# A change to a kernel

A Trainium2 kernel in raw Bass. Each change is traced through the code before it is run; then its result is given, and at the end why.

## The inputs

From the reference program:

~~~python
kernel_name = 'mk_conv_seq_d1_conv_nchw256_a8ae09'
_drawn_inputs = setup_inputs
def setup_inputs(seed: int = 0):
    np.random.seed(seed)
    _w = jnp.asarray
    def _rec_inputs():
        import jax
        import jax.numpy as jnp
        _gk = jax.random.key(seed)
        x = -0.000125 + 0.9999 * jax.random.normal(jax.random.fold_in(_gk, 1), (8, 256, 128, 128), jnp.float32)
        return x
    x = _rec_inputs()
    def _L0_conv_setup():
        import jax, jax.numpy as jnp
        import numpy as np
        M = 7
        EPS = 1e-08
        def _aniso_kernels(params):
            theta = jnp.arctan2(params[:, 0], params[:, 1]) / 2.0 + jnp.pi / 2.0
            lam1 = jnp.exp(params[:, 2])
            lam2 = 1.0 / (lam1 + EPS)
            lin = jnp.linspace(-(M // 2), M // 2, M, dtype=params.dtype)
            yy, xx = jnp.meshgrid(lin, lin, indexing='ij')
            cos_t = jnp.cos(theta)[:, None, None]
            sin_t = jnp.sin(theta)[:, None, None]
            x_rot = xx * cos_t + yy * sin_t
            y_rot = -xx * sin_t + yy * cos_t
            k = jnp.exp(-(x_rot ** 2 / (2.0 * lam1[:, None, None] ** 2) + y_rot ** 2 / (2.0 * lam2[:, None, None] ** 2)))
            return k / (k.sum(axis=(1, 2), keepdims=True) + EPS)
        key = jax.random.key(seed)
        ks = jax.random.split(key, 6)
        B, C, H, W = (8, 256, 128, 128)
        return {'x': jax.random.normal(ks[0], (B, C, H, W), dtype=jnp.float32), 'w1': jax.random.normal(ks[1], (M * M, 32), dtype=jnp.float32) * 0.1, 'b1': jnp.zeros((32,), dtype=jnp.float32), 'w2': jax.random.normal(ks[2], (32, 3), dtype=jnp.float32) * 0.1, 'b2': jnp.zeros((3,), dtype=jnp.float32), 'wr': jax.random.normal(ks[3], (256, 256), dtype=jnp.float32) * (1.0 / 16.0)}
    _L0_conv_all = _L0_conv_setup()
    _L0_conv_in = {k: v for k, v in _L0_conv_all.items() if k in ('w1', 'b1', 'w2', 'b2', 'wr', )}
    del _L0_conv_all
    return {
        "x": x,
        "L0_conv_w1": _L0_conv_in["w1"],
        "L0_conv_b1": _L0_conv_in["b1"],
        "L0_conv_w2": _L0_conv_in["w2"],
        "L0_conv_b2": _L0_conv_in["b2"],
        "L0_conv_wr": _L0_conv_in["wr"],
    }
def setup_inputs(seed=0):
    import zlib
    import numpy as np
    out = dict(_drawn_inputs(seed))
    spreads = {'L0_conv_b1': (0.0, 0.324), 'L0_conv_b2': (0.0, 0.1)}
    factors = {'L0_conv_w1': 4.141}
    for name, (base, spread) in spreads.items():
        noise = np.random.default_rng([zlib.crc32(name.encode()), seed]).standard_normal(out[name].shape)
        drawn = base * np.exp(spread * noise) if base else spread * noise
        out[name] = jnp.asarray(drawn.astype(out[name].dtype))
    for name, factor in factors.items():
        out[name] = (out[name] * factor).astype(out[name].dtype)
    return out
~~~

## The kernel

This version passes the check below. Parts that the changes do not touch are left out, as marked.

~~~python
from contextlib import ExitStack
import numpy as np
import concourse.bass as bass
from concourse import mybir
F32 = mybir.dt.float32
ALU = mybir.AluOpType
ACT = mybir.ActivationFunctionType
AX = mybir.AxisListType
P = 128
NB, C, H, W = 8, 256, 128, 128
KS = 7
R = 3
EPS = 1e-8
TH = 2.0 * np.pi / 128
CH = C // P
NR = 7
FG = C // 32
ROWS = 4
TILES = H // ROWS
UNITS = TILES // 2
TOTAL = NB * TILES
SLOTS = 4 * UNITS
XS = 3
ZS = 5
RS = 16
CN = 32
OG = 16
GI = C // OG
CENTRE_PAIRS = 25
GLAG = 2
EARLY = 4
FRONT_PLACE = [[0, 1, 2, 3, 4, 5, 0, 1], [4, 5, 0, 1, 4, 5, 0, 1]]
def front_place(b, g):
    return FRONT_PLACE[b][g] if b < 2 else g % 2
def front_loads(b, g):
    return 1 + sum(front_place(bb, gg) == front_place(b, g) for bb in range(b + 1) for gg in range(FG)
                   if (bb, gg) < (b, g))
def place_before(b, g):
    k = b * FG + g
    for i in range(k - 1, -1, -1):
        if front_place(*divmod(i, FG)) == front_place(b, g):
            return divmod(i, FG)
TERMS = [(0, 1, 0, 1, 1), (0, -1, 1, 1, 2), (0, 1, 0, 2, 3), (0, -1, 1, 2, 4), (0, 1, 0, 3, 5), (0, -1, 1, 3, 6),
         (1, 1, 0, 1, 0), (1, 2, 0, 2, 1), (1, -2, 1, 2, 2), (1, 2, 0, 3, 3), (1, -2, 1, 3, 4),
# ... lines 45 to 48 left out
SCALES = [-1, 1, -2, 2]
def term_rounds():
    rounds, left = [], list(TERMS)
    while left:
        seen, now = set(), []
        for t in list(left):
            if t[0] not in seen:
                seen.add(t[0])
                now.append(t)
                left.remove(t)
        rounds.append(now)
    return rounds
ROUNDS = term_rounds()
AT_SPEC, AT_FREQ, AT_HID, AT_PAR, AT_EPS, AT_EPST, AT_TAB, AT_WKN, AT_KN, AT_KAP = 3, 4, 9, 12, 19, 20, 24, 28, 29, 32
AT_BT = {0: 0, 5: 1, 8: 2, 11: 3}
AT_BM = {1: 0, 6: 1, 10: 2, 14: 3}
AT_INIT = {34: 0, 38: 1, 42: 2, 46: 3}
AT_RAW = {15: 0, 23: 1, 27: 2, 35: 3, 39: 4, 47: 5, 55: 6, 59: 7}
AT_TURN = {17: 0, 26: 1, 30: 2, 36: 3, 40: 4, 48: 5, 56: 6, 60: 7}
LOAD_SLOTS = [0, 2, 4, 6, 8, 10, 12, 14, 16, 18, 20, 22, 24, 25, 26, 28, 29, 30, 31, 33, 36, 38, 40, 42, 43, 44, 46, 48,
              49, 50, 52, 53]
AT_LOAD = {s: divmod(i, 4) for i, s in enumerate(LOAD_SLOTS)}
TERM_SLOTS = [25, 26, 27, 27, 27, 28, 29, 30, 31, 31, 31, 32, 33, 35, 35, 35, 36, 37, 39, 39, 39, 40, 41, 43]
AT_ROUND = {s: [i for i, at in enumerate(TERM_SLOTS) if at == s] for s in TERM_SLOTS}
FLAT = [t for now in ROUNDS for t in now]
AT_PAD = {47: 0, 49: 1, 52: 2, 56: 3}
AT_GT = {49: 0, 50: 1, 53: 2, 57: 3}
AT_TOTAL, AT_MAG, AT_CENTRE, AT_RAD, AT_HALF, AT_LAM, AT_EXPO, AT_EXP, AT_NORM, AT_CMAP = 5, 6, 7, 15, 16, 18, 19, 21, 22, 23
FIRST_RAW = {8: 0, 11: 1, 14: 2, 17: 3, 20: 4, 22: 5, 25: 6, 30: 7}
FIRST_TURN = {12: 0, 14: 1, 17: 2, 20: 3, 22: 4, 24: 5, 27: 6, 33: 7}
FIRST_MIX = {13: 0, 16: 1, 19: 2, 21: 3}
def a_order():
    items = []
    for p in range(-1, NB - 1):
        q, f = p + 1, p + 2
        for s in range(SLOTS):
            for at, name in ((AT_SPEC, "spec"), (AT_FREQ, "freq"), (AT_HID, "hid"), (AT_PAR, "par"), (AT_EPS, "eps"),
                             (AT_EPST, "epst"), (AT_TAB, "tab"), (AT_WKN, "wkn"), (AT_KN, "kn"), (AT_KAP, "kap")):
                if s == at:
                    items.append((name, q, 0))
            for at, name in ((AT_BT, "bt"), (AT_BM, "bm"), (AT_INIT, "init"), (AT_GT, "gt")):
                if s in at:
                    items.append((name, q, at[s]))
            for at, name in ((AT_RAW, "raw"), (AT_TURN, "turn")):
                if s in at and 2 <= f < NB:
                    items.append((name, f, at[s]))
    return {item: i for i, item in enumerate(items)}
def waves(sign):
    n = np.arange(P)
    s = np.where(n % 2 == 1, float(sign), 1.0)
    cols = [s]
    for q in range(1, R + 1):
        cols += [s * np.cos(TH * q * n), s * np.sin(TH * q * n)]
    return np.stack(cols, 1)
def wrapped():
    v = np.zeros((KS, NR, NR), complex)
    def wave(q, s):
        u = np.zeros(NR, complex)
        if q == 0:
            u[0] = 1
        else:
            u[2 * abs(q) - 1] = 1
            u[2 * abs(q)] = s * 1j * np.sign(q)
        return u
    for j in range(-R, R + 1):
        for q in range(-R, R + 1):
            src = q + j
            if -R <= src <= R and ((j > 0 and q < 0 <= src) or (j < 0 and q >= 0 > src)):
                v[j + R] += np.outer(wave(q, 1), wave(src, -1)) / P
    return v
CORNER_PAIRS = [(a, b) for a in range(R + 1, KS) for b in range(KS)]
GAMMA_ORDER = np.arange(C).reshape(4, 4, 4, 4).transpose(0, 2, 1, 3).reshape(C)
def tables():
# ... lines 122 to 158 left out
    for a, (ca, sa) in enumerate(zip(cosines, sines)):
# ... lines 160 to 162 left out
        freq[place(sa, 0) + (im + 6 + 7 * a,)] = 1
        for b, (cb, sb) in enumerate(zip(cosines, sines)):
            for side, at in ((1, 7 + 7 * a + b), (-1, 5 + 7 * a - b)):
                freq[place(ca, cb) + (at,)] += 1
                freq[place(sa, sb) + (at,)] -= side
                freq[place(ca, sb) + (im + at,)] += 1
                freq[place(sa, cb) + (im + at,)] += side
    f32 = lambda a: np.ascontiguousarray(a.astype(np.float32))
    return {
        "proj": f32(proj), "waves_m": f32(waves_m), "gather": f32(gather), "freq": f32(freq), "trig": f32(trig),
        "grid": f32(np.stack([xx, yy], 1)), "corner": f32(corner), "ident": f32(np.eye(P)),
        "fold": f32(fold), "spread_m": f32(spread_m),
        "expand": f32(expand.reshape(P, P)),
        "comb": f32(comb.reshape(P, H // CN, CN * 4)),
    }
def build(nc, xn_d, xc_d, xm_d, w1a, w1b, b1, w2, b2, wrt, wrg, tab, out):
    with ExitStack() as ctx:
        def sb(name, shape, dt=F32):
            return ctx.enter_context(nc.sbuf_tensor(name, shape, dt))
        def sem(name):
            return ctx.enter_context(nc.semaphore(name))
        res = sb("res", [P, RS, ROWS, C])
        zs = sb("zs", [P, ZS, ROWS, C])
        xc = sb("xc", [P, XS, CH, ROWS * P])
        xn = sb("xn", [P, 2, 4, 8, P])
        turned = sb("turned", [P, GI, P])
        gd = sb("gd", [P, NR, C])
        bmix = sb("bmix", [P, 8 * C])
        beta = sb("beta", [P, 2 * NR, C])
        raw = sb("raw", [P, 512])
        kn8 = sb("kn8", [P, 2, H, 8])
        dsb = sb("dsb", [P, 2, 512])
# ... lines 195 to 208 left out
        wrg_sb = sb("wrg_sb", [P, CH, C])
# ... lines 210 to 230 left out
        corner_terms = gd[0:49, :, :].rearrange("p r o -> p (r o)")[:, 0:len(CORNER_PAIRS) * 49]\
            .rearrange("p (i f) -> p i f", f=49)
        places = [xn[:, 0, :, :, :], xn[:, 1, :, :, :]]
        places += [res[:, 4 * k:4 * k + 4, :, :].rearrange("p t n o -> p t (n o)").rearrange("p t (c m) -> p t c m", m=P)
                   for k in range(4)]
        ps = ctx.enter_context(nc.psum_tensor("ps", [P, 8, 512], F32))
        A = 7
        D = 6
        first_in = sem("first_in")
        const_in = sem("const_in")
        const_set = sem("const_set")
        xn_in = [sem(f"xn_in{i}") for i in range(6)]
        pre_mm, pre_sb, pre_turn, pre_beta = sem("pre_mm"), sem("pre_sb"), sem("pre_turn"), sem("pre_beta")
        xc_in = [sem(f"xc_in{i}") for i in range(XS)]
        xm_in = [sem(f"xm_in{i}") for i in range(RS)]
        stored = [sem(f"stored{i}") for i in range(RS)]
        a_mm, a_read = sem("a_mm"), sem("a_read")
        z_mm, z_sb = sem("z_mm"), sem("z_sb")
        d_mm, d_sb = sem("d_mm"), sem("d_sb")
        q_mm, y_set = sem("q_mm"), sem("y_set")
        gam_mm, gam_add = sem("gam_mm"), sem("gam_add")
        r_add = sem("r_add")
        sq_set, power_set, mag_set, cen_set = sem("sq_set"), sem("power_set"), sem("mag_set"), sem("cen_set")
        hid_set = sem("hid_set")
        rsq_set, rad_set, hsq_set = sem("rsq_set"), sem("rad_set"), sem("hsq_set")
        half_set, lam_set = sem("half_set"), sem("lam_set")
        expo_set, exp_set, kern_set = sem("expo_set"), sem("exp_set"), sem("kern_set")
        tab_set, cmap_set = sem("tab_set"), sem("cmap_set")
        gamma_done, pad_set = sem("gamma_done"), sem("pad_set")
        dve_step = sem("dve_step")
        first_consts = [(proj, tab["proj"]), (ident, tab["ident"])]
        consts = [(waves_m, tab["waves_m"]), (gather, tab["gather"]), (freq, tab["freq"]), (trig, tab["trig"]), (grid, tab["grid"]),
                  (corner, tab["corner"]), (fold, tab["fold"]),
                  (spread_m, tab["spread_m"]), (expand, tab["expand"]), (comb, tab["comb"]),
                  (wrt_sb, wrt), (wrg_sb, wrg), (w1a_sb, w1a), (w1b_sb, w1b), (b1_sb, b1), (w2_sb, w2), (b2_sb, b2)]
        CONST_READY = 16 * len(consts)
        MEMSETS = 5
        at_a = a_order()
        def front_used(engine, b, g):
            if b < 2:
                engine.wait_ge(pre_mm, b * FG + g + 1)
            else:
                engine.wait_ge(a_mm, at_a["raw", b, g] + 1)
        def gam_before(u):
            return min(4 * (u + GLAG), GI * 4 * NB)
        block_ctx = ctx.enter_context(nc.Block())
        @block_ctx.sync
        def _(sp):
            def load_piece(b, g, i):
                if i == 0 and place_before(b, g):
                    front_used(sp, *place_before(b, g))
                at, c = front_place(b, g), 32 * g + 8 * i
                sp.dma_start(places[at][:, i, :, :], xn_d[b, :, c:c + 8, :]).then_inc(xn_in[at], 16)
            def load_front(b, g):
                for i in range(4):
                    load_piece(b, g, i)
            def load_mix(t):
                if t >= XS:
                    sp.wait_ge(z_mm, 2 * (t - XS) + 2)
                sp.dma_start(xc[:, t % XS, :, :], xc_d[t // TILES, t % TILES]).then_inc(xc_in[t % XS], 16)
            def load_res(t):
                if t >= RS:
                    sp.wait_ge(stored[t % RS], 16 * (t // RS))
                elif t % 4 == 0:
                    front_used(sp, *[divmod(k, FG) for k in range(2 * FG)
                                     if front_place(*divmod(k, FG)) == 2 + t // 4][-1])
                n = ROWS * (t % TILES)
                sp.dma_start(res[:, t % RS, :, :], xm_d[t // TILES, :, n:n + ROWS, :]).then_inc(xm_in[t % RS], 16)
            for dst, src in first_consts:
                sp.dma_start(dst[:], src).then_inc(first_in, 16)
# ... lines 301 to 324 left out
        def _(pool):
            for t in range(TOTAL):
                pool.wait_ge(y_set, 4 * (t + 1))
                pool.wait_ge(gam_add, GI * (t // 8 + 1))
                v = res[:, t % RS, :, :]
                nc.gpsimd.tensor_tensor(v, v, zs[:, t % ZS, :, :], ALU.add).then_inc(r_add, 1)
                pool.wait_ge(r_add, t + 1)
                n = ROWS * (t % TILES)
                pool.dma_start(out[t // TILES, :, n:n + ROWS, :], v).then_inc(stored[t % RS], 16)
            for s in range(RS):
                pool.wait_ge(stored[s], 16 * (TOTAL // RS))
        @block_ctx.tensor
        def _(pe):
            mm = nc.tensor.matmul
            tr = nc.tensor.transpose
            def bank_free(name, b, i=0):
                n = at_a[name, b, i]
                if n:
                    pe.wait_ge(a_read, n)
            def front_project(b, g):
                pe.wait_ge(xn_in[front_place(b, g)], 64 * front_loads(b, g))
                bank_free("raw", b, g)
                for a in range(2):
                    for j in range(4):
                        last = mm(ps[32 * j:32 * j + 32, A, :], proj[:, a, :], xn[:, g % 2, :, 2 * j + a, :],
                                  start=(a == 0), stop=(a == 1))
                last.then_inc(a_mm, 1)
            def first_project(b, g):
                k = b * FG + g
                pe.wait_ge(xn_in[front_place(b, g)], 64 * front_loads(b, g))
                if k >= 2:
                    pe.wait_ge(pre_sb, k - 1)
                for a in range(2):
                    for j in range(4):
                        last = mm(ps[32 * j:32 * j + 32, 4 + k % 2, :], proj[:, a, :],
                                  places[front_place(b, g)][:, :, 2 * j + a, :], start=(a == 0), stop=(a == 1))
                last.then_inc(pre_mm, 1)
            def first_turn(b, g):
                k = b * FG + g
                pe.wait_ge(pre_sb, k + 1)
                if k >= 2:
                    pe.wait_ge(pre_beta, k - 1)
                for i in range(4):
                    last = tr(ps[:, 2 + k % 2, P * i:P * (i + 1)], dsb[:, k % 2, P * i:P * (i + 1)], ident[:])
                last.then_inc(pre_turn, 1)
            def front_turn(b, g):
                bank_free("turn", b, g)
                for i in range(4):
                    last = tr(ps[:, A, P * i:P * (i + 1)], raw[:, P * i:P * (i + 1)], ident[:])
                last.then_inc(a_mm, 1)
            def mix(t, pair):
                if pair == 0:
                    pe.wait_ge(xc_in[t % XS], 16 * (t // XS + 1))
                if t >= 1:
                    pe.wait_ge(z_sb, 2 * t - 1 + pair)
                for i in range(2):
                    n = 2 * pair + i
                    for h in range(CH):
                        last = mm(ps[:, pair, C * i:C * (i + 1)], xc[:, t % XS, h, P * n:P * (n + 1)],
                                  wrt_sb[:, h, :], start=(h == 0), stop=(h == CH - 1))
                last.then_inc(z_mm, 1)
            def clear_delta():
                zeros = kn8[:, 0, 0:64, :].rearrange("p n s -> p (n s)")
                mm(ps[:, D, :], zeros[:, 0:P], zeros, start=True, stop=True)
            def project(u):
                b, first = divmod(8 * u, H)
                pe.wait_ge(z_sb, 4 * u + 4)
                if u >= 1:
                    pe.wait_ge(d_sb, u)
                for e in range(2):
                    for j in range(4):
                        last = mm(ps[32 * j:32 * j + 8, D, C * e:C * (e + 1)], kn8[:, b % 2, first + 4 * e + j, :],
                                  zs[:, (2 * u + e) % ZS, j, :], start=True, stop=True)
                last.then_inc(d_mm, 1)
            def spread(u):
                pe.wait_ge(d_sb, u + 1)
                pe.wait_ge(gam_add, gam_before(u + 1))
                if u >= 1:
                    pe.wait_ge(y_set, 8 * u)
                for e in range(2):
                    for j in range(4):
                        last = mm(ps[:, 2 + j, C * e:C * (e + 1)], expand[32 * j:32 * j + 8, :],
                                  dsb[32 * j:32 * j + 8, u % 2, C * e:C * (e + 1)], start=True, stop=True)
                last.then_inc(q_mm, 1)
            def gamma_spread(u):
# ... lines 410 to 413 left out
                if u >= 1:
                    pe.wait_ge(y_set, 8 * u)
                if u == -GLAG:
                    pe.wait_ge(pre_beta, 2 * FG)
                pe.wait_ge(a_read, at_a["gt", b, v] + 1)
                if gam_before(u) > 0:
                    pe.wait_ge(gam_add, gam_before(u))
                for i in range(4):
                    for j in range(4):
                        rows = slice(32 * j, 32 * j + 32)
                        tile = ps[:, 2 + j, :].rearrange("p (n o) -> p n o", o=OG)
                        last = mm(tile[:, :, 4 * i:4 * i + 4], turned[rows, 4 * v + i, :], comb[rows, ci, :],
                                  start=True, stop=True)
                last.then_inc(gam_mm, 1)
            def slot(p, s):
                q, f = p + 1, p + 2
                if q < NB:
                    chain(q, s)
                if f == 1:
                    if s in FIRST_RAW:
                        first_project(f, FIRST_RAW[s])
                    if s in FIRST_TURN:
                        first_turn(f, FIRST_TURN[s])
                    if s in FIRST_MIX:
                        mix(FIRST_MIX[s], 0)
                        mix(FIRST_MIX[s], 1)
                elif f < NB:
                    if s in AT_RAW:
                        front_project(f, AT_RAW[s])
                    if s in AT_TURN:
                        front_turn(f, AT_TURN[s])
            def chain(q, s):
                if s == AT_SPEC:
                    bank_free("spec", q)
                    for j in range(4):
                        last = mm(ps[32 * j:32 * j + 32, A, :], waves_m[:, 0, :],
                                  beta[:, 2 * j:2 * j + 2, :].rearrange("p r o -> p (r o)"), start=True, stop=True)
                    last.then_inc(a_mm, 1)
                if s == AT_FREQ:
                    bank_free("freq", q)
                    for r in range(2):
                        last = mm(ps[0:32 + CENTRE_PAIRS, A, 0:C], freq[:, r, :], raw[:, C * r:C * (r + 1)],
                                  start=(r == 0), stop=(r == 1))
                    last.then_inc(a_mm, 1)
                if s in AT_BT:
                    i = AT_BT[s]
                    bank_free("bt", q, i)
                    for r in range(2 * i, min(2 * i + 2, NR)):
                        for h in range(CH):
                            at = P * (2 * (r % 2) + h)
                            last = tr(ps[:, A, at:at + P], beta[:, NR + r, P * h:P * (h + 1)], ident[:])
                    last.then_inc(a_mm, 1)
                if s in AT_BM:
                    i = AT_BM[s]
                    bank_free("bm", q, i)
                    for r in range(2 * i, min(2 * i + 2, NR)):
                        for h in range(CH):
                            at = P * (2 * (r % 2) + h)
                            last = mm(ps[:, A, C * (r % 2):C * (r % 2 + 1)], raw[:, at:at + P], wrg_sb[:, h, :],
                                      start=(h == 0), stop=(h == CH - 1))
                    last.then_inc(a_mm, 1)
                if s == AT_HID:
                    bank_free("hid", q)
                    pe.wait_ge(cen_set, q + 1)
                    mm(ps[0:32, A, 0:1], w1a_sb[:], cen[:], start=True, stop=False)
                    mm(ps[0:32, A, 0:1], w1b_sb[:], cen[0:CENTRE_PAIRS - 1, :],
                       start=False, stop=True).then_inc(a_mm, 1)
                if s == AT_PAR:
                    bank_free("par", q)
                    pe.wait_ge(hid_set, q + 1)
                    mm(ps[:, A, 0:3], hid_rep[:], w2_sb[:], start=True, stop=False)
                    mm(ps[:, A, 0:3], ones[0:1, :], b2_sb[:], start=False, stop=True).then_inc(a_mm, 1)
                if s == AT_EPS:
                    bank_free("eps", q)
                    for j in range(4):
                        last = mm(ps[32 * j:32 * j + 32, A, :], waves_m[:, 1, :], bmix[:, 512 * j:512 * j + 512],
                                  start=True, stop=True)
                    last.then_inc(a_mm, 1)
                if s == AT_EPST:
                    bank_free("epst", q)
                    for r in range(2):
                        last = mm(ps[0:49, A, 0:C], gather[:, r, :], raw[:, C * r:C * (r + 1)],
                                  start=(r == 0), stop=(r == 1))
                    last.then_inc(a_mm, 1)
                if s == AT_TAB:
                    bank_free("tab", q)
                    pe.wait_ge(kern_set, q + 1)
                    for t in range(2):
                        mm(ps[:, A, 8 * t:8 * t + 7], trig[:, t, :], kern[0:KS, 56:63], start=True, stop=True)
                        mm(ps[0:KS, A, P * (1 + t):P * (2 + t)], kern[0:KS, 56:63], trig[:, t, :], start=True, stop=True)
                        last = mm(ps[32 * t:32 * t + KS, A, 384:512], kern[0:KS, 49:56], trig[:, t, :],
                                  start=True, stop=True)
                    last.then_inc(a_mm, 1)
                if s == AT_WKN:
                    bank_free("wkn", q)
                    pe.wait_ge(tab_set, q + 1)
                    for t in range(2):
                        mm(ps[:, A, 0:H], ptab[:, t, :], trig[:, t, :], start=(t == 0), stop=(t == 1))
                    for r in range(3):
                        last = mm(ps[:, A, H * (1 + r):H * (2 + r)], fold[:, r, :], ks2[:], start=True, stop=True)
                    last.then_inc(a_mm, 1)
                if s == AT_KN:
                    bank_free("kn", q)
                    for r in range(3, NR):
                        last = mm(ps[:, A, H * (r - 3):H * (r - 2)], fold[:, r, :], ks2[:], start=True, stop=True)
                    last.then_inc(a_mm, 1)
                if s == AT_KAP:
                    bank_free("kap", q)
                    pe.wait_ge(cmap_set, q + 1)
                    mm(ps[0:49, A, 0:C], cmap[:], eps_t[:], start=True, stop=True).then_inc(a_mm, 1)
                if s in AT_INIT:
                    i = AT_INIT[s]
                    bank_free("init", q, i)
                    for r in range(2 * i, min(2 * i + 2, NR)):
                        last = mm(ps[:, A, C * (r % 2):C * (r % 2 + 1)], spread_m[:, r, :], kap[:], start=True, stop=True)
                    last.then_inc(a_mm, 1)
                if s in AT_GT:
                    v = AT_GT[s]
                    bank_free("gt", q, v)
                    pe.wait_ge(pad_set, 4 * q + v + 1)
                    for i in range(4):
                        idx = 4 * v + i
                        src = padded[:, OG * idx:OG * (idx + 1), :].rearrange("p o r -> p (o r)")
                        last = tr(ps[:, A, P * i:P * (i + 1)], src, ident[:])
                    last.then_inc(a_mm, 1)
            pe.wait_ge(first_in, 16 * len(first_consts))
            for g in range(FG):
                first_project(0, g)
                if g >= 1:
                    first_turn(0, g - 1)
            first_turn(0, FG - 1)
            pe.wait_ge(pre_beta, FG)
            pe.wait_ge(const_in, CONST_READY)
            pe.wait_ge(const_set, MEMSETS)
            clear_delta()
            for u in range(-UNITS, NB * UNITS):
                p, s = u // UNITS, 4 * (u % UNITS)
                if 2 * u >= EARLY:
# ... lines 552 to 560 left out
                slot(p, s + 2)
                if 2 * u >= EARLY:
                    mix(2 * u + 1, 1)
                if u >= -GLAG:
                    gamma_spread(u)
                slot(p, s + 3)
                if u >= 0:
                    project(u)
            spread(NB * UNITS - 1)
        @block_ctx.scalar
        def _(act):
            def copy(o, i):
                return nc.scalar.activation(o, i, ACT.Copy)
            def bank_full(name, b, i=0):
                act.wait_ge(a_mm, at_a[name, b, i] + 1)
            def front_raw(b, g):
                bank_full("raw", b, g)
                copy(raw[:], ps[:, A, :]).then_inc(a_read, 1)
            def front_turned(b, g):
                bank_full("turn", b, g)
                copy(beta[:, :, 32 * g:32 * (g + 1)],
                     ps[:, A, :].rearrange("p (c r) -> p r c", r=16)[:, 0:2 * NR, :]).then_inc(a_read, 1)
            def first_raw(b, g):
                k = b * FG + g
                act.wait_ge(pre_mm, k + 1)
                if k >= 2:
                    act.wait_ge(pre_turn, k - 1)
                copy(dsb[:, k % 2, :], ps[:, 4 + k % 2, :]).then_inc(pre_sb, 1)
            def first_turned(b, g):
                k = b * FG + g
                act.wait_ge(pre_turn, k + 1)
                copy(beta[:, :, 32 * g:32 * (g + 1)],
                     ps[:, 2 + k % 2, :].rearrange("p (c r) -> p r c", r=16)[:, 0:2 * NR, :]).then_inc(pre_beta, 1)
            def z_rows(t, pair):
                act.wait_ge(z_mm, 2 * t + pair + 1)
                if t >= ZS:
                    act.wait_ge(r_add, t - ZS + 1)
                copy(zs[:, t % ZS, 2 * pair:2 * pair + 2, :], ps[:, pair, :].rearrange("p (n o) -> p n o", n=2))\
                    .then_inc(z_sb, 1)
            def delta_rows(u):
                act.wait_ge(d_mm, u + 1)
                if u >= 2:
                    act.wait_ge(q_mm, u - 1)
                copy(dsb[:, u % 2, :], ps[:, D, :]).then_inc(d_sb, 1)
            def chain(q, s):
                if s in AT_BT:
                    i = AT_BT[s]
                    width = 512 if i < 3 else 256
                    bank_full("bt", q, i)
                    copy(raw[:, 0:width], ps[:, A, 0:width]).then_inc(a_read, 1)
                if s in AT_BM:
                    i = AT_BM[s]
                    width = 512 if i < 3 else 256
                    bank_full("bm", q, i)
                    copy(bmix[:, 512 * i:512 * i + width], ps[:, A, 0:width]).then_inc(a_read, 1)
                if s == AT_SPEC:
                    bank_full("spec", q)
                    copy(raw[:], ps[:, A, :]).then_inc(a_read, 1)
                if s == AT_FREQ:
                    bank_full("freq", q)
                    nc.scalar.activation(power[:], ps[0:32 + CENTRE_PAIRS, A, 0:C], ACT.Square).then_inc(a_read, 1)
                if s == AT_MAG:
                    act.wait_ge(power_set, q + 1)
                    nc.scalar.activation(power[0:CENTRE_PAIRS, :], power[0:CENTRE_PAIRS, :], ACT.Sqrt,
                                         scale=(1.0 / (P * C)) ** 2).then_inc(mag_set, 1)
                if s == AT_RAD:
                    act.wait_ge(rsq_set, q + 1)
                    nc.scalar.activation(pc[:, 14:15], pc[:, 13:14], ACT.Sqrt).then_inc(rad_set, 1)
                if s == AT_LAM:
                    act.wait_ge(hsq_set, q + 1)
                    nc.scalar.activation(pc[:, 20:21], pc[:, 19:20], ACT.Sqrt).then_inc(half_set, 1)
                    nc.scalar.activation(pc[:, 27:28], pc[:, 2:3], ACT.Exp).then_inc(lam_set, 1)
                if s == AT_EXP:
                    act.wait_ge(expo_set, q + 1)
                    nc.scalar.activation(g4[:], g3[:], ACT.Exp, scale=-1.0).then_inc(exp_set, 1)
                if s == AT_EPS:
                    bank_full("eps", q)
                    copy(raw[:], ps[:, A, :]).then_inc(a_read, 1)
                if s == AT_EPST:
                    bank_full("epst", q)
                    copy(eps_t[:], ps[0:49, A, 0:C]).then_inc(a_read, 1)
                if s == AT_WKN:
                    bank_full("wkn", q)
                    copy(wt[:, q % 2, :], ps[:, A, 0:H])
                    copy(kn8[:, q % 2, :, 0:3].rearrange("p n r -> p r n"),
                         ps[:, A, H:4 * H].rearrange("p (r n) -> p r n", r=3)).then_inc(a_read, 1)
                if s == AT_KN:
                    bank_full("kn", q)
                    copy(kn8[:, q % 2, :, 3:7].rearrange("p n r -> p r n"),
                         ps[:, A, :].rearrange("p (r n) -> p r n", r=4)).then_inc(a_read, 1)
                if s == AT_KAP:
                    bank_full("kap", q)
                    copy(kap[0:49, :], ps[0:49, A, 0:C]).then_inc(a_read, 1)
                if s in AT_PAD:
                    v = AT_PAD[s]
                    act.wait_ge(gamma_done, q + 1)
                    copy(padded[:, 64 * v:64 * v + 64, 0:NR].rearrange("p o r -> p r o"),
                         gd[:, :, 64 * v:64 * v + 64]).then_inc(pad_set, 1)
                if s in AT_GT:
                    v = AT_GT[s]
                    bank_full("gt", q, v)
                    copy(turned[:, 4 * v:4 * v + 4, :], ps[:, A, :].rearrange("p (i m) -> p i m", m=P))\
                        .then_inc(a_read, 1)
            def slot(p, s):
                q, f = p + 1, p + 2
                if q < NB:
                    chain(q, s)
                if f == 1:
                    if s in FIRST_RAW:
                        first_raw(f, FIRST_RAW[s])
                    if s in FIRST_TURN:
                        first_turned(f, FIRST_TURN[s])
                    if s in FIRST_MIX:
                        z_rows(FIRST_MIX[s], 0)
                        z_rows(FIRST_MIX[s], 1)
                elif f < NB:
                    if s in AT_RAW:
                        front_raw(f, AT_RAW[s])
                    if s in AT_TURN:
                        front_turned(f, AT_TURN[s])
            for g in range(FG):
                first_raw(0, g)
                if g >= 1:
                    first_turned(0, g - 1)
            first_turned(0, FG - 1)
            for u in range(-UNITS, NB * UNITS):
                p, s = u // UNITS, 4 * (u % UNITS)
                if u >= 1:
                    delta_rows(u - 1)
                for i in range(4):
                    if 2 * u >= EARLY:
                        z_rows(2 * u + i // 2, i % 2)
                    slot(p, s + i)
            delta_rows(NB * UNITS - 1)
        @block_ctx.vector
        def _(dve):
# ... lines 697 to 699 left out
            def mark(ins):
                step[0] += 1
                ins.then_inc(dve_step, 1)
            def settle():
                dve.wait_ge(dve_step, step[0])
            def link(ins):
                mark(ins)
                settle()
# ... lines 708 to 714 left out
            def col(i, j=None):
                return pc[:, i:(i + 1 if j is None else j)]
            def bank_full(name, b, i=0):
                dve.wait_ge(a_mm, at_a[name, b, i] + 1)
            def total_power(k):
                dve.wait_ge(a_read, at_a["freq", k, 0] + 1)
                real, imag = power[0:CENTRE_PAIRS, :], power[32:32 + CENTRE_PAIRS, :]
                tt(real, real, imag, ALU.add).then_inc(power_set, 1)
            def centre(k):
                dve.wait_ge(mag_set, k + 1)
                nc.vector.tensor_reduce(cen[:], power[0:CENTRE_PAIRS, :], AX.X, ALU.add).then_inc(cen_set, 1)
            def hidden(k):
                bank_full("hid", k)
                ts(hid[:], ps[0:32, A, 0:1], b1_sb[:], 0.0, ALU.add, ALU.max).then_inc(a_read, 1)
                dve.wait_ge(a_read, at_a["hid", k, 0] + 1)
                ts(hid_rep[:], ones[:], hid[:], None, ALU.mult).then_inc(hid_set, 1)
            def direction(k):
                bank_full("par", k)
                cp(col(0, 3), ps[:, A, 0:3]).then_inc(a_read, 1)
                dve.wait_ge(a_read, at_a["par", k, 0] + 1)
                link(stt(col(3, 5), col(0, 2), -1.0, col(0, 2), ALU.mult, ALU.max))
                link(tt(col(5), col(3), col(4), ALU.max))
# ... lines 737 to 743 left out
            def half_angle(k):
                dve.wait_ge(rad_set, k + 1)
                link(nc.vector.reciprocal(col(15), col(14)))
                link(ts(col(16, 18), col(9, 11), col(15), None, ALU.mult))
                link(stt(col(18), col(17), -1.0, col(17), ALU.mult, ALU.max))
                ts(col(19), col(18), 0.5, 0.5, ALU.mult, ALU.add).then_inc(hsq_set, 1)
# ... lines 750 to 779 left out
            def normalise(k):
                dve.wait_ge(exp_set, k + 1)
                link(nc.vector.tensor_reduce(col(34), g4[:, 0:49], AX.X, ALU.add))
                link(ts(col(35), col(34), EPS, None, ALU.add))
                link(nc.vector.reciprocal(col(36), col(35)))
                ts(kern[:], g4[:], col(36), None, ALU.mult).then_inc(kern_set, 1)
            def corner_map(k):
                dve.wait_ge(kern_set, k + 1)
                if k >= 1:
                    dve.wait_ge(pad_set, 4 * k)
                first = KS * (R + 1)
                weights = kern[0:49, first:49].unsqueeze(2).broadcast_to([49, len(CORNER_PAIRS), 49])
                link(tt(corner_terms, corner[:], weights, ALU.mult))
                nc.vector.tensor_reduce(cmap[:], corner_terms.rearrange("p i f -> p f i"), AX.X, ALU.add)\
                    .then_inc(cmap_set, 1)
            def scale_tables(k):
                bank_full("tab", k)
                mark(cp(ptab[:, 0, :], ps[0:KS, A, P:2 * P]))
                mark(ts(ptab[:, 1, :], ps[0:KS, A, 2 * P:3 * P], -1.0, None, ALU.mult))
                for t in range(2):
                    mark(cp(ks2[32 * t:32 * t + KS, :], ps[32 * t:32 * t + KS, A, 384:512]))
                src = ps[:, A, 0:16].rearrange("p (t d) -> p t d", t=2)[:, :, 4:7]
                for i, s in enumerate(SCALES):
                    mark(ts(kn[:, i, :].rearrange("p (t d) -> p t d", t=2), src, s / P, None, ALU.mult))
                settle()
                dve.sem_inc(tab_set, 1)
                dve.sem_inc(a_read, 1)
            def gamma(k, s, terms):
                settle()
                added = [i for at, i in AT_INIT.items() if at < s]
                if added:
                    dve.wait_ge(a_read, at_a["init", k, added[-1]] + 1)
                dve.wait_ge(cmap_set, k + 1)
                for i in terms:
# ... lines 814 to 819 left out
            def corner_part(k, i):
                rows = slice(2 * i, min(2 * i + 2, NR))
                bank_full("init", k, i)
                settle()
                tt(gd[:, rows, :], gd[:, rows, :],
                   ps[:, A, 0:C * (rows.stop - rows.start)].rearrange("p (r o) -> p r o", o=C), ALU.add)\
                    .then_inc(a_read, 1)
                if i == 3:
                    dve.wait_ge(a_read, at_a["init", k, 3] + 1)
                    nc.vector.memset(padded[:, :, NR:8], 0.0).then_inc(gamma_done, 1)
            def weigh(u):
                b, first = divmod(8 * u, H)
                dve.wait_ge(q_mm, u + 1)
                if first == 0:
                    dve.wait_ge(a_read, at_a["kn", b, 0] + 1)
                for e in range(2):
                    for j in range(4):
                        n = first + 4 * e + j
                        v = zs[:, (2 * u + e) % ZS, j, :]
                        stt(v, v, wt[:, b % 2, n:n + 1], ps[:, 2 + j, C * e:C * (e + 1)],
                            ALU.mult, ALU.add).then_inc(y_set, 1)
            def gamma_add(u, i):
                chunk, v = divmod(u + GLAG, 4)
                if chunk >= NB * 4:
                    return
                if (v, i) == (0, 0):
                    for t in range(8 * chunk, 8 * chunk + 8):
                        dve.wait_ge(xm_in[t % RS], 16 * (t // RS + 1))
                dve.wait_ge(gam_mm, u + GLAG + 1)
                first, o = 8 * chunk % RS, OG * (4 * v + i)
                rows = res[:, first:first + 8, :, :].rearrange("p t n o -> p (t n) o")[:, :, o:o + OG]
                tt(rows, rows, ps[:, 2 + i, :].rearrange("p (n o) -> p n o", o=OG), ALU.add).then_inc(gam_add, 1)
# ... lines 852 to 874 left out
            def slot(p, s):
                if p + 1 < NB:
                    small(p + 1, s)
            for u in range(-UNITS, NB * UNITS):
# ... lines 879 to 887 left out
                slot(p, s + 3)
            weigh(NB * UNITS - 1)
def kernel(x, L0_conv_w1, L0_conv_b1, L0_conv_w2, L0_conv_b2, L0_conv_wr):
    import concourse.bacc as bacc
# ... lines 892 to 894 left out
    mid = 24
    wr = np.ascontiguousarray(np.asarray(L0_conv_wr).T.reshape(CH, P, C).transpose(1, 0, 2))
    tiles = x.reshape(NB, CH, P, TILES, ROWS * W)
    arrays = {
        "xn": np.ascontiguousarray(x.transpose(0, 2, 1, 3)),
        "xc": np.ascontiguousarray(tiles.transpose(0, 3, 2, 1, 4)),
        "xm": np.ascontiguousarray(x.transpose(0, 3, 2, 1)),
        "w1a": np.ascontiguousarray(np.concatenate([w1[mid + 1:], w1[mid:mid + 1]])),
        "w1b": np.ascontiguousarray(w1[mid - 1::-1]),
        "b1": np.ascontiguousarray(np.asarray(L0_conv_b1).reshape(32, 1)),
        "w2": np.ascontiguousarray(L0_conv_w2),
        "b2": np.ascontiguousarray(np.asarray(L0_conv_b2).reshape(1, 3)),
        "wrt": wr,
        "wrg": np.ascontiguousarray(wr[:, :, GAMMA_ORDER]),
    }
    arrays.update(tables())
    nc = bacc.Bacc("TRN2", target_bir_lowering=False, num_devices=1)
    aps = {n: nc.dram_tensor(f"in_{n}", a.shape, mybir.dt.from_np(a.dtype), kind="ExternalInput").ap()
           for n, a in arrays.items()}
    out = nc.dram_tensor("out", (NB, W, H, C), F32, kind="ExternalOutput").ap()
    own = {n: aps[n] for n in ("w1a", "w1b", "b1", "w2", "b2", "wrt", "wrg")}
    tab = {n: a for n, a in aps.items() if n not in own and n not in ("xn", "xc", "xm")}
    build(nc, xn_d=aps["xn"], xc_d=aps["xc"], xm_d=aps["xm"], **own, tab=tab, out=out)
    r = run_bass_kernel_spmd(nc, [{f"in_{n}": a for n, a in arrays.items()}], core_ids=[0])
    return np.ascontiguousarray(r.results[0]["out"].transpose(0, 3, 2, 1))
~~~

## The check

Each version is built for the chip and then run in the instruction-level simulator with its race detector on. The run must end, and the outputs must be finite and agree with the reference within bounds. A version can fail by a data race, a semaphore race, a deadlock, NaN or inf, wrong values, a read of memory that it has not written, or a refusal by the build. The simulator fills memory that was never written with NaN and refuses most reads of bytes that still belong to an earlier tile.

## Change 1, to the kernel above

~~~diff
--- before.py
+++ after.py
@@ -62,6 +62,9 @@
 AT_SPEC, AT_FREQ, AT_HID, AT_PAR, AT_EPS, AT_EPST, AT_TAB, AT_WKN, AT_KN, AT_KAP = 3, 4, 9, 12, 19, 20, 24, 28, 29, 32
 AT_BT = {0: 0, 5: 1, 8: 2, 11: 3}
 AT_BM = {1: 0, 6: 1, 10: 2, 14: 3}
+AT_MOVE = {s + 1: g for s, g in ((15, 0), (23, 1), (27, 2), (35, 3), (39, 4), (47, 5), (55, 6), (59, 7))}
+AT_FETCH = {39: 0, 63: 1}
+LATE_BM = {6: 0, 9: 1, 10: 2, 14: 3}
 AT_INIT = {34: 0, 38: 1, 42: 2, 46: 3}
 AT_RAW = {15: 0, 23: 1, 27: 2, 35: 3, 39: 4, 47: 5, 55: 6, 59: 7}
 AT_TURN = {17: 0, 26: 1, 30: 2, 36: 3, 40: 4, 48: 5, 56: 6, 60: 7}
@@ -86,7 +89,8 @@
                              (AT_EPST, "epst"), (AT_TAB, "tab"), (AT_WKN, "wkn"), (AT_KN, "kn"), (AT_KAP, "kap")):
                 if s == at:
                     items.append((name, q, 0))
-            for at, name in ((AT_BT, "bt"), (AT_BM, "bm"), (AT_INIT, "init"), (AT_GT, "gt")):
+            for at, name in ((AT_BT if q < 2 else {}, "bt"), (AT_BM if q < 2 else LATE_BM, "bm"), (AT_INIT, "init"),
+                             (AT_GT, "gt")):
                 if s in at:
                     items.append((name, q, at[s]))
             for at, name in ((AT_RAW, "raw"), (AT_TURN, "turn")):
@@ -175,7 +179,7 @@
         "expand": f32(expand.reshape(P, P)),
         "comb": f32(comb.reshape(P, H // CN, CN * 4)),
     }
-def build(nc, xn_d, xc_d, xm_d, w1a, w1b, b1, w2, b2, wrt, wrg, tab, out):
+def build(nc, xn_d, xc_d, xm_d, w1a, w1b, b1, w2, b2, wrt, wrg, tab, moved_d, out):
     with ExitStack() as ctx:
         def sb(name, shape, dt=F32):
             return ctx.enter_context(nc.sbuf_tensor(name, shape, dt))
@@ -257,6 +261,7 @@
         expo_set, exp_set, kern_set = sem("expo_set"), sem("exp_set"), sem("kern_set")
         tab_set, cmap_set = sem("tab_set"), sem("cmap_set")
         gamma_done, pad_set = sem("gamma_done"), sem("pad_set")
+        moved_out, moved_in = sem("moved_out"), sem("moved_in")
         dve_step = sem("dve_step")
         first_consts = [(proj, tab["proj"]), (ident, tab["ident"])]
         consts = [(waves_m, tab["waves_m"]), (gather, tab["gather"]), (freq, tab["freq"]), (trig, tab["trig"]), (grid, tab["grid"]),
@@ -455,7 +460,7 @@
                         last = mm(ps[0:32 + CENTRE_PAIRS, A, 0:C], freq[:, r, :], raw[:, C * r:C * (r + 1)],
                                   start=(r == 0), stop=(r == 1))
                     last.then_inc(a_mm, 1)
-                if s in AT_BT:
+                if s in AT_BT and q < 2:
                     i = AT_BT[s]
                     bank_free("bt", q, i)
                     for r in range(2 * i, min(2 * i + 2, NR)):
@@ -463,7 +468,7 @@
                             at = P * (2 * (r % 2) + h)
                             last = tr(ps[:, A, at:at + P], beta[:, NR + r, P * h:P * (h + 1)], ident[:])
                     last.then_inc(a_mm, 1)
-                if s in AT_BM:
+                if s in AT_BM and q < 2:
                     i = AT_BM[s]
                     bank_free("bm", q, i)
                     for r in range(2 * i, min(2 * i + 2, NR)):
@@ -471,6 +476,15 @@
                             at = P * (2 * (r % 2) + h)
                             last = mm(ps[:, A, C * (r % 2):C * (r % 2 + 1)], raw[:, at:at + P], wrg_sb[:, h, :],
                                       start=(h == 0), stop=(h == CH - 1))
+                    last.then_inc(a_mm, 1)
+                if s in LATE_BM and q >= 2:
+                    i = LATE_BM[s]
+                    bank_free("bm", q, i)
+                    pe.wait_ge(moved_in, 16 * CH * (q - 1))
+                    for r in range(2 * i, min(2 * i + 2, NR)):
+                        for h in range(CH):
+                            last = mm(ps[:, A, C * (r % 2):C * (r % 2 + 1)], beta[:, NR + r, P * h:P * (h + 1)],
+                                      wrg_sb[:, h, :], start=(h == 0), stop=(h == CH - 1))
                     last.then_inc(a_mm, 1)
                 if s == AT_HID:
                     bank_free("hid", q)
@@ -573,13 +587,29 @@
                 return nc.scalar.activation(o, i, ACT.Copy)
             def bank_full(name, b, i=0):
                 act.wait_ge(a_mm, at_a[name, b, i] + 1)
+            groups_out = [0]
+            def raw_free():
+                if groups_out[0]:
+                    act.wait_ge(moved_out, 16 * 8 * groups_out[0])
             def front_raw(b, g):
                 bank_full("raw", b, g)
+                raw_free()
                 copy(raw[:], ps[:, A, :]).then_inc(a_read, 1)
+            def front_move(b, g):
+                act.wait_ge(a_read, at_a["raw", b, g] + 1)
+                for k in range(8):
+                    first = 16 * k + NR
+                    act.dma_start(moved_d[b, g, :, k].rearrange("i r m -> r i m"),
+                                  raw[first:first + NR, :].rearrange("r (i m) -> r i m", m=P)).then_inc(moved_out, 16)
+                groups_out[0] += 1
+            def front_fetch(b, h):
+                act.wait_ge(moved_out, 16 * 8 * groups_out[0])
+                act.dma_start(beta[:, NR:2 * NR, P * h:P * (h + 1)],
+                              moved_d[b, 4 * h:4 * h + 4].rearrange("g i k r m -> (g i k) r m")).then_inc(moved_in, 16)
             def front_turned(b, g):
                 bank_full("turn", b, g)
-                copy(beta[:, :, 32 * g:32 * (g + 1)],
-                     ps[:, A, :].rearrange("p (c r) -> p r c", r=16)[:, 0:2 * NR, :]).then_inc(a_read, 1)
+                copy(beta[:, 0:NR, 32 * g:32 * (g + 1)],
+                     ps[:, A, :].rearrange("p (c r) -> p r c", r=16)[:, 0:NR, :]).then_inc(a_read, 1)
             def first_raw(b, g):
                 k = b * FG + g
                 act.wait_ge(pre_mm, k + 1)
@@ -603,18 +633,20 @@
                     act.wait_ge(q_mm, u - 1)
                 copy(dsb[:, u % 2, :], ps[:, D, :]).then_inc(d_sb, 1)
             def chain(q, s):
-                if s in AT_BT:
+                if s in AT_BT and q < 2:
                     i = AT_BT[s]
                     width = 512 if i < 3 else 256
                     bank_full("bt", q, i)
                     copy(raw[:, 0:width], ps[:, A, 0:width]).then_inc(a_read, 1)
-                if s in AT_BM:
-                    i = AT_BM[s]
+                at_bm = AT_BM if q < 2 else LATE_BM
+                if s in at_bm:
+                    i = at_bm[s]
                     width = 512 if i < 3 else 256
                     bank_full("bm", q, i)
                     copy(bmix[:, 512 * i:512 * i + width], ps[:, A, 0:width]).then_inc(a_read, 1)
                 if s == AT_SPEC:
                     bank_full("spec", q)
+                    raw_free()
                     copy(raw[:], ps[:, A, :]).then_inc(a_read, 1)
                 if s == AT_FREQ:
                     bank_full("freq", q)
@@ -635,6 +667,7 @@
                     nc.scalar.activation(g4[:], g3[:], ACT.Exp, scale=-1.0).then_inc(exp_set, 1)
                 if s == AT_EPS:
                     bank_full("eps", q)
+                    raw_free()
                     copy(raw[:], ps[:, A, :]).then_inc(a_read, 1)
                 if s == AT_EPST:
                     bank_full("epst", q)
@@ -674,10 +707,14 @@
                         z_rows(FIRST_MIX[s], 0)
                         z_rows(FIRST_MIX[s], 1)
                 elif f < NB:
+                    if s in AT_FETCH:
+                        front_fetch(f, AT_FETCH[s])
                     if s in AT_RAW:
                         front_raw(f, AT_RAW[s])
                     if s in AT_TURN:
                         front_turned(f, AT_TURN[s])
+                    if s in AT_MOVE:
+                        front_move(f, AT_MOVE[s])
             for g in range(FG):
                 first_raw(0, g)
                 if g >= 1:
@@ -911,9 +948,10 @@
     nc = bacc.Bacc("TRN2", target_bir_lowering=False, num_devices=1)
     aps = {n: nc.dram_tensor(f"in_{n}", a.shape, mybir.dt.from_np(a.dtype), kind="ExternalInput").ap()
            for n, a in arrays.items()}
+    moved = nc.dram_tensor("moved", (NB, FG, 4, 8, NR, P), F32).ap()
     out = nc.dram_tensor("out", (NB, W, H, C), F32, kind="ExternalOutput").ap()
     own = {n: aps[n] for n in ("w1a", "w1b", "b1", "w2", "b2", "wrt", "wrg")}
     tab = {n: a for n, a in aps.items() if n not in own and n not in ("xn", "xc", "xm")}
-    build(nc, xn_d=aps["xn"], xc_d=aps["xc"], xm_d=aps["xm"], **own, tab=tab, out=out)
+    build(nc, xn_d=aps["xn"], xc_d=aps["xc"], xm_d=aps["xm"], **own, tab=tab, moved_d=moved, out=out)
     r = run_bass_kernel_spmd(nc, [{f"in_{n}": a for n, a in arrays.items()}], core_ids=[0])
     return np.ascontiguousarray(r.results[0]["out"].transpose(0, 3, 2, 1))
~~~

### Trace

1. The hunks in order.
 - Constants: `AT_MOVE` = {16:0, 24:1, 28:2, 36:3, 40:4, 48:5, 56:6, 60:7}, `AT_FETCH` = {39:0, 63:1}, `LATE_BM` = {6:0, 9:1, 10:2, 14:3}.
 - `a_order`: drops "bt" for q >= 2 and places "bm" by `LATE_BM`. This changes the numbering of `a_mm` and `a_read`.
 - `build`: takes `moved_d` and adds the semaphores `moved_out` and `moved_in`.
 - PE: BT and the old BM run only for q < 2. The late BM reads `beta[:, NR + r, ...]` and writes bank 7.
 - ACT: adds `raw_free`, `front_move` (raw to DRAM) and `front_fetch` (DRAM to beta rows 7..13). `front_turned` now writes beta rows 0..6 only.
 - ACT chain and slot: follow the new tables.
 - `kernel`: adds the DRAM tensor `moved`, shape (8, 8, 4, 8, 7, 128).

2. Layout of the moved data. Does the fetched beta hold what BT used to produce? The old copy used `"p (c r) -> p r c", r=16` over four 128-column transposes, so raw partition 16k + r in block i is channel 32g + 8i + k. The move sends `raw[first:first + NR, :]` with first = 16k + 7 to `moved_d[b, g, :, k]`, ordered r, i, m. The fetch flattens `"g i k r m -> (g i k) r m"`, so partition 32g' + 8i + k is the channel within half h. The late matmul takes `beta[:, NR + r, P * h:P * (h + 1)]` as lhsT with `wrg_sb[:, h, :]`, contracting channels and giving output partition m. That equals the old result. The views are 4 x 4 x 8 = 128 partitions, 7 rows and 128 columns on both sides. Closed.

3. DRAM write before read. Each group issues 8 DMAs of +16. Fetch h=0 comes at slot 39, ahead of `front_raw` and after moves at 16, 24, 28 and 36, so `groups_out` = 4 and the wait is 512. Fetch h=1 at slot 63 follows moves 4..7, so the wait is 1024 for the first image. Each wait equals the whole count issued so far, so a partial count cannot satisfy it. That is the Trainium skill's rule ("DMA: Bandwidth & Descriptors") that only the full increment means the data has landed. Closed for `moved_d`.

4. Reuse of raw. The move waits `act.wait_ge(a_read, at_a["raw", b, g] + 1)` before its DMAs read raw. The next writers are `front_raw`, SPEC and EPS. For f=2, g=0 the move is at slot 16 and EPS at 19, where `raw_free()` waits 128. After the move at slot 60, the next writer for q >= 2 is SPEC at slot 3, also behind `raw_free()`. BT, which has no such wait, runs for q=1 in period 0 at slots 0..11, before the first move at 16. Closed.

5. Reuse of beta rows 7..13 by the fetch. In period 0 the fetch for f=2 at slot 39 overwrites rows read by BT and SPEC of q=1. ACT has already passed `bank_full("bt", q, i)` up to slot 11 and `bank_full("spec", q)` at slot 3, so those reads are complete. In period 1 the fetch for f=3 at slot 39 would follow `bank_full("bm", q, 3)` at slot 14. Closed for write after read.

6. Which PE instructions read rows 7..13 after a fetch? The late BM has `pe.wait_ge(moved_in, 16 * CH * (q - 1))`. For q=2 this is 32, exactly two fetches; for q=7 it is 192, six images' worth. The late BM is covered.
 SPEC is the other reader. It reads `beta[:, 2 * j:2 * j + 2, :]` for j = 0..3, which is rows 0..7. At j=3 it is rows 6 and 7, and row 7 is NR + 0, the first row of the fetched half. Does anything make SPEC wait for the fetch?

7. The order in question, for q=2. ACT issues the fetch of h=1 at period 0, slot 63; it writes `beta[:, 7:14, 128:256]`. PE reaches SPEC at period 1, slot 3. Its only wait there is `bank_free("spec", q)`, which is `a_read` >= at_a["spec", 2, 0]. With BT gone, no item sits at slots 0..2. The item before it is the turn at slot 60, which ACT read and counted before issuing the fetch.
 The late BM's `moved_in` wait is at slot 6, after SPEC. `moved_in` is waited on nowhere else in the printed code. ACT's later counts (`z_sb`, `d_sb`, `a_read`) show at most that the fetch was issued, and issue is not completion for a DMA. The `moved_out` waits cover the moves, not the fetch. The h=0 fetch at slot 39 is likewise unordered with SPEC's columns 0..127 of row 7.
 Before the change, row 7 was written by `front_turned` and counted in `a_read`, so SPEC was ordered. Now a DMA write and a PE read of the same bytes have no edge between them. Even if the unseen `freq` table discards row 7's spectrum, the read still occurs. This is a data race.

8. The bank 7 sequence must match `a_order`. Late BM slots 6, 9, 10, 14 meet `AT_HID` = 9. `a_order` appends the named items first, so at slot 9 "hid" has number n and "bm",1 has n+1. In the PE chain, the block `if s in LATE_BM and q >= 2` stands before `if s == AT_HID`. At slot 9 PE first executes `bank_free("bm", q, 1)`, waiting for `a_read` >= n+1. That needs item n, "hid", to be read by DVE, whose `bank_full("hid", k)` needs `a_mm` >= n+1. PE would raise that only with an instruction standing behind its own wait. The same coincidence did not exist in the old tables (`AT_BM` 1, 6, 10, 14; `AT_BT` 0, 5, 8, 11). PE therefore stops for ever at period 1, slot 9.

9. Could a surplus `a_read` increment release it? The printed readers raise it once per item: WKN once after two copies, the table scaling once by `sem_inc`, the corner part once each. No surplus appears. The deadlock holds on every schedule that gets that far.

10. Remaining operands. The act-issued DMAs touch SBUF and DRAM only, with no cast. The late stationary operand is a contiguous 128-column slice of beta, and outputs stay 256 columns wide in one bank. No new SBUF tensor is added. Closed.

11. Weighing. Two faults stand, both in image q=2. The missing `moved_in` edge before SPEC is structural, whatever the timing, and is met at slot 3. The circular wait between late BM 1 and HID is certain too but is met at slot 9, later on the same PE queue. With the race detector on, the unordered access to beta row 7 should be reported first. If the detector let it by, the run would end in the deadlock. The forecast is a data race, with deadlock as the alternative.

Verdict before the run: it fails with a data race (chance of passing: 2 in 100).

### Result

The version failed with a data race.

~~~text
RaceCondition: Single-core race (core 0)
READ(beta) without proper synchronization with prior op WRITE(beta) that updates moved_in to 16, but this READ only waited on moved_in >= 0. The prior op is SDMA packets on HWDGE queue of Activation (qActDynamicHW) engines 0,1,2,3,4,5,6,7,8,9,10,11,12,13,14,15 (#32 on engine 0).
Prior Instruction I-12827 : ACT DMACopy wait:S[moved_out]>=512 out=[dt.float32@beta_set+1792:[[3584, 128], [256, 7], [1, 128]]] in=[dt.float32@moved_set+458752:[[128, 896], [1, 1], [1, 128]]] queue=qActDynamicHW mode=Copy oob_is_err=True cce_op=AluOpType.bypass single_packet=False ant_dge_precooked=False  update:S[moved_in]+=16
Current Instruction I-4374 :  PE Matmult out=[dt.float32@ps_set+396800:[[4096, 32], [1, 512]]] in=[dt.float32@beta_set+1536:[[3584, 128], [1, 512]], dt.float32@waves_m_sb_set:[[64, 128], [1, 32]]] start_tensor_calc=True stop_tensor_calc=True tile_size=(128, 32) tile_position=(0, 96)  update:S[a_mm]++1
~~~

## Trying a fix

Step 7 found it: I-12827 is the h=0 fetch (`moved_out` >= 512, offset 1792, row 7), and I-4374 is SPEC's j=3 read (offset 1536, rows 6 and 7). SPEC needs the `moved_in` count for `q >= 2`; step 8's circular wait needs slot 8 instead of 9.

~~~diff
--- before.py
+++ after.py
@@ -65,5 +65,5 @@
 AT_MOVE = {s + 1: g for s, g in ((15, 0), (23, 1), (27, 2), (35, 3), (39, 4), (47, 5), (55, 6), (59, 7))}
 AT_FETCH = {39: 0, 63: 1}
-LATE_BM = {6: 0, 9: 1, 10: 2, 14: 3}
+LATE_BM = {6: 0, 8: 1, 10: 2, 14: 3}
 AT_INIT = {34: 0, 38: 1, 42: 2, 46: 3}
 AT_RAW = {15: 0, 23: 1, 27: 2, 35: 3, 39: 4, 47: 5, 55: 6, 59: 7}
@@ -451,4 +451,6 @@
                 if s == AT_SPEC:
                     bank_free("spec", q)
+                    if q >= 2:
+                        pe.wait_ge(moved_in, 16 * CH * (q - 1))
                     for j in range(4):
                         last = mm(ps[32 * j:32 * j + 32, A, :], waves_m[:, 0, :],
~~~

At q=2 SPEC waits for 32, both fetches; the next image's fetch is issued only after ACT passes late BM 3, so no uncounted increment races. ACT issues the slot 63 fetch without needing PE's next slot 3, so no cycle arises. Slot 8 holds no other bank 7 item for q >= 2. The left-out `freq` table likely gives row 7 no weight; its transposed contents and the left-out readers of `beta` are the remaining risk. Chance of passing: 85 in 100.

The patched version passed the check.

The pass confirms that both orders hold in the simulator; it was not run on a chip. The wait cures the race and moving the second late BM removes the circular wait, though neither hunk was tested alone. SPEC can no longer overlap the h=1 fetch, and the wait at the late BM becomes redundant on the same queue. The cause's "needs slot 8" is too narrow: slot 7 is free too. The forecast's word on `freq` is a guess at left-out lines.

## Why change 1 failed

The rule, from the Trainium skill's DMA page, is that only the full completion increment shows that data landed. In the passing kernel `front_turned` wrote row 7 and its `a_read` increment protected SPEC.

The race exists on a chip. Whether its row 7 result matters depends on `freq`, whose construction is partly left out. The circular wait would hang a chip: an engine must not wait for a count that needs its own later instruction.

The trace in hindsight. Steps 6 and 7 decided the race, and step 7 names the h=0 fetch beside h=1. Recounted: 16 × 8 × 4 = 512, 16 × 2 × 1 = 32, and 192 for q=7.

Step 8's second fault follows from the printed code: `a_order` puts "hid" before "bm" at slot 9, while PE's late BM block stands before HID. No run shows it, since the race stopped the first run and the patched version no longer has it. The result settles which fault is met first. Step 7 rightly left `freq` open. The pass, with row 7 holding the moved data, shows only that the outputs stay within the bounds; the lines that build `freq` are partly left out.

To carry over. When part of a buffer changes from an engine copy to a DMA, list every reader of those rows, including one whose slice only brushes the first moved row, and check that each is ordered either before the DMA is issued or after its full completion count, by its own wait or through an earlier one. When slots are moved, compare the order in the numbering table with the engine's block order wherever two items share a slot.
